# A change to a kernel

A Trainium2 kernel in raw Bass. Each change is traced through the code before it is run; then its result is given, and at the end why.

## The inputs

The reference program's inputs, by name, type and shape:

~~~text
x: float32 [2, 1024, 256]
fside_Bx1x1024x16_0: float32 [2, 1, 256, 16]
cond_1024: float32 [2, 256]
L0_cond_W: float32 [256, 256]
L0_cond_fc_bias: float32 [256]
L0_ffn_router_weight: float32 [256, 16]
L0_ffn_gate_up_proj: float32 [16, 256, 256]
L0_ffn_gate_up_proj_bias: float32 [16, 256]
L0_ffn_down_proj: float32 [16, 128, 256]
L0_ffn_down_proj_bias: float32 [16, 256]
~~~

## The kernel

This version passes the check below. Parts that the changes do not touch are left out, as marked.

~~~python
import concourse.bass as bass
from concourse import mybir
from contextlib import ExitStack
FP32 = mybir.dt.float32
FP32R = mybir.dt.float32r
BF16 = mybir.dt.bfloat16
U32 = mybir.dt.uint32
I32 = mybir.dt.int32
ALU = mybir.AluOpType
ACT = mybir.ActivationFunctionType
AX = mybir.AxisListType
ALPHA, LIMIT = 1.702, 7.0
SIG_MAX = 0.9999933036
def adaln_moe_ffn(nc, x, fside, cond, cond_w, fc_bias, router_w, gate_up, gate_up_bias, down, down_bias, out):
    P = 128
    B, S, H = x.shape
    R = fside.shape[3]
    E, _, F2 = gate_up.shape
    INTER = F2 // 2
    TOPK = 2
    T = B * S
    NT = T // P
    HC = H // P
    GT = 4
    NG = NT // GT
    GPB = NG // B
    MAX_BLOCKS = T * TOPK // P + E - 1
    PAIRS_IN_BODY = 4
    RING = 2 * PAIRS_IN_BODY
    ITERS = -(-MAX_BLOCKS // RING)
    NB = ITERS * RING
    REGION = T + P
    XROWS = E * REGION + P
    WE = 2
    WARM0, WARM_GAP, WARM1, WARM2, WARM3 = 11, 10, 16, 4, 24
    PARTS = ("hi", "lo")
    SPLIT_AT = (0, WE, 3 * WE, 5 * WE, E)
    SPLIT_AFTER = [range(SPLIT_AT[g], SPLIT_AT[g + 1], WE) for g in range(NG)]
    RW = H + 1
    SKIP = T * TOPK
    E1 = E + 1
    x_v = x.rearrange("b (t p) h -> p (b t) h", p=P)
    out_v = out.rearrange("b (t p) h -> p (b t) h", p=P)
    xs = nc.dram_tensor("dispatched", (XROWS, RW), FP32, kind="Internal").ap()
    rs = nc.dram_tensor("pair_results", (T * TOPK, H), FP32, kind="Internal").ap()
    rs_v = rs.rearrange("(k t p) h -> p k t h", p=P, k=TOPK)
    ctx = ExitStack()
    with ctx:
        def sb(name, shape, dt=FP32):
            return ctx.enter_context(nc.sbuf_tensor(name, shape, dt))
        def sem(name):
            return ctx.enter_context(nc.semaphore(name))
# ... lines 53 to 58 left out
        wd_raw = sb("wd_raw", [P, E * H])
        wgu = {"hi": sb("wgu_hi", [P, E * HC * F2], FP32R), "lo": wgu_raw[:, :].bitcast(FP32R)}
        wd = {"hi": sb("wd_hi", [P, E * H], FP32R), "lo": wd_raw[:, :].bitcast(FP32R)}
        braw = sb("braw", [E, 2, F2])
        bsplit = {part: sb(f"bsplit_{part}", [E, 2, F2], FP32R) for part in PARTS}
        db3 = sb("db3", [3 * E, H], FP32R)
        brow = sb("brow", [2, E * F2], FP32R)
        ones_rf = sb("ones_rf", [2, P])
        ones_r = sb("ones_r", [2, P], FP32R)
        ident = sb("ident", [P, P])
        tri = sb("tri", [P, P], BF16)
        trif = sb("trif", [E1, E1])
        ones_b = sb("ones_b", [P, P], BF16)
        ones_f = sb("ones_f", [E1, P])
        iota_e = sb("iota_e", [P, E])
        ebase = sb("ebase", [P, E])
        iota_blk = sb("iota_blk", [E1, NB])
        iota_cnt = sb("iota_cnt", [E1, NT])
        ecol = sb("ecol", [E1, 4])
        pad = sb("pad", [P, RW])
        room = sb("room", [P, 4, 2 * 2 * INTER])
        w_nat = room[:, 0, :].rearrange("p (c i) -> p c i", c=HC)
        fsT = room[0:R, 1, :].rearrange("r (b h) -> r b h", b=B)
        fsTs = room[0:R, 2, :].rearrange("r (b h) -> r b h", b=B)
        wT = sb("wT", [P, HC, H])
        weff = sb("weff", [P, B, HC, H])
        cbias = sb("cbias", [P, B, HC])
# ... lines 86 to 110 left out
        rowat = sb("rowat", [E1, NB])
        rowown = sb("rowown", [E1, NB])
        table = sb("table", [1, 2, NB], I32)
        yg = sb("yg", [P, RING, RW])
        idx = sb("idx", [P, RING], U32)
        ygT = {part: sb(f"ygT_{part}", [P, 2, 2, HC, P], FP32R) for part in PARTS}
        sig, up1, gup, act = (room[:, n, :].rearrange("p (b j f) -> p b j f", b=2, j=2) for n in range(4))
        actT = {part: sb(f"actT_{part}", [P, 2, 2, P], FP32R) for part in PARTS}
        res = sb("res", [P, RING, H])
        xT = yg[:, :, :].rearrange("p a b -> p (a b)")[:, 0:2 * HC * GT * P].rearrange(
            "p (b c s) -> p b c s", b=2, c=HC)
        scoreT = [ygT[part][0:3 * E].rearrange("e a b c s -> e (a b c s)") for part in PARTS]
        yT = res[:, :, :].rearrange("p a b -> p (a b)").rearrange("p (b c s) -> p b c s", b=2, c=HC)
        def second(t):
            return yg[:, t, 0:H] if t < RING else res[:, t - RING, :]
        bank = [ctx.enter_context(nc.psum_tensor(f"bank{i}", [P, 512], FP32)) for i in range(8)]
        s_ident0 = sem("s_ident0")
        s_ident = sem("s_ident")
        s_const = sem("s_const")
# ... lines 130 to 134 left out
        s_router_in = sem("s_router_in")
        s_x = [sem(f"s_x{g}") for g in range(NG)]
        s_w = [sem(f"s_w{n}") for n in range(E // WE)]
        s_whi = sem("s_whi")
        s_wlo = sem("s_wlo")
        s_bsplit = sem("s_bsplit")
        s_brow = sem("s_brow")
        s_db3 = sem("s_db3")
        s_ones_r = sem("s_ones_r")
        s_wT_ps = sem("s_wT_ps")
        s_wT = sem("s_wT")
        s_side_ps = sem("s_side_ps")
        s_eb = sem("s_eb")
        s_prefill = sem("s_prefill")
        s_fsT_ps = sem("s_fsT_ps")
# ... lines 150 to 172 left out
        s_table = sem("s_table")
        s_yg = [sem(f"s_yg{u}") for u in range(PAIRS_IN_BODY)]
        s_ygT_ps = sem("s_ygT_ps")
        s_yhi = sem("s_yhi")
        s_ylo = sem("s_ylo")
        s_gu = sem("s_gu")
        s_sig = sem("s_sig")
        s_act = sem("s_act")
        s_actT_ps = sem("s_actT_ps")
        s_ahi = sem("s_ahi")
        s_alo = sem("s_alo")
        s_dn = sem("s_dn")
        s_res = sem("s_res")
        s_stored = [sem(f"s_stored{u}") for u in range(PAIRS_IN_BODY)]
        s_idx = sem("s_idx")
        s_dv = sem("s_dv")
# ... lines 189 to 200 left out
        cond_ps = [bank[2 + c] for c in range(HC)]
        lg_ps = bank[4][:, 0:GT * E].rearrange("p (t e) -> p t e", t=GT)
        rank_ps = bank[5][:, 0:GT * E].rearrange("p (t e) -> p t e", t=GT)
        yn_ps = [bank[6 + i][:, :].rearrange("p (t h) -> p t h", t=2) for i in range(2)]
        scoreT_ps = [bank[g][0:3 * E, :] for g in range(NG)]
        db_ps = [bank[n][:, :].rearrange("p (t h) -> p t h", t=2) for n in (6, 7, 0, 1, 2, 3, 6, 7)]
        ygT_ps = [bank[i][:, :].rearrange("p (j c s) -> p j c s", j=2, c=HC) for i in range(2)]
        gu_ps = [bank[2 + i][:, :].rearrange("p (j f) -> p j f", j=2) for i in range(2)]
        actT_ps = [bank[4 + i][:, 0:2 * P].rearrange("p (j s) -> p j s", j=2) for i in range(2)]
        dn_ps = [bank[6 + i][:, :].rearrange("p (j h) -> p j h", j=2) for i in range(2)]
        block = ctx.enter_context(nc.Block())
        def need(eng, semaphore, value):
            if not isinstance(value, int) or value > 0:
                eng.wait_ge(semaphore, value)
        def table_values(engine, row, start, n, top_value):
            return nc.values_load_multi_w_load_instructions(
                table[0:1, row, bass.ds(start, n)], engines=[engine], min_val=0, max_val=top_value,
                skip_runtime_bounds_check_because="the table's rows and experts come from counts that sum to "
                                                  "the number of pairs, whatever the inputs")[1]
        halves = [[range(t, t + GT // 2) for t in (g * GT, g * GT + GT // 2)] for g in range(NG)]
        def first_choices_placed(engine, g):
            for h in range(2):
                engine.wait_ge(s_first[g][h], 16 * GT // 2)
        def xT_copies(g, c):
            return g * HC + c + (1 if g == 0 and c == 0 else 0)
        def earlier(i, u, n):
            return (i, u - n) if u >= n else (i - 1, u - n + PAIRS_IN_BODY)
        @block.sync
        def _(sp):
            sp.dma_start(fs_nat[:, :, :, :], fside.rearrange("b a (c p) r -> p (b a) c r", p=P)).then_inc(s_side_in, 16)
            sp.dma_start(w_nat[:, :, :], cond_w.rearrange("(c p) i -> p c i", p=P)).then_inc(s_w_in, 16)
            def load_x(g):
                sp.dma_start(x_sb[:, g * GT:(g + 1) * GT, :], x_v[:, g * GT:(g + 1) * GT, :]).then_inc(s_x[g], 16)
            load_x(0)
            sp.dma_start(fcb[:, :], fc_bias.rearrange("(c p) -> p c", p=P),
                         allow_slow_non_contiguous=True).then_inc(s_bias_in, 16)
            for b in range(B):
                sp.dma_start(cnd[:, b, :], cond[b, :].rearrange("(c p) -> p c", p=P),
                             allow_slow_non_contiguous=True).then_inc(s_bias_in, 16)
            load_x(1)
            sp.dma_start(rw[:, :, :], router_w.rearrange("(c p) e -> p c e", p=P)).then_inc(s_router_in, 16)
# ... lines 242 to 245 left out
            def load_weights(e):
                gu, dn = slice(e * HC * F2, (e + WE) * HC * F2), slice(e * H, (e + WE) * H)
                sp.dma_start(wgu_raw[:, gu].rearrange("p (e c f) -> p (e c) f", c=HC, f=F2),
                             gate_up[e:e + WE, :, :].rearrange("e (c p) f -> p (e c) f", p=P)).then_inc(s_w[e // WE], 16)
                sp.dma_start(wd_raw[:, dn].rearrange("p (e h) -> p e h", h=H),
                             down[e:e + WE, :, :].rearrange("e p h -> p e h")).then_inc(s_w[e // WE], 16)
            def prefill(e, n):
                sp.dma_start(xs[e * REGION:(e + n) * REGION, :].rearrange("(e r) c -> r e c", r=REGION)[0:P, :, :],
                             pad[:, :].unsqueeze(1).broadcast_to([P, n, RW])).then_inc(s_prefill, 16)
            for e in range(0, 4 * WE, WE):
                load_weights(e)
            sp.wait_ge(s_pad, 2)
            prefill(0, E // 4)
            first_choices_placed(sp, 0)
            load_weights(4 * WE)
            prefill(E // 4, E // 4)
            sp.wait_ge(s_bsplit, 2)
            for row, part in enumerate(PARTS):
                sp.dma_start(brow[row:row + 1, :].bitcast(FP32).rearrange("a (e f) -> a e f", e=E),
                             bsplit[part][:, 0, :].bitcast(FP32)).then_inc(s_brow, 16)
            for n, part in enumerate(("hi", "lo", "hi")):
                sp.dma_start(db3[n * E:(n + 1) * E, :].bitcast(FP32),
                             bsplit[part][:, 1, :].bitcast(FP32)).then_inc(s_db3, 16)
            first_choices_placed(sp, 1)
            for e in range(5 * WE, 7 * WE, WE):
                load_weights(e)
# ... lines 272 to 278 left out
            def load_blocks(i, rows=None):
                rows = rows or table_values(mybir.EngineType.SP, 0, i * RING, RING, XROWS - P)
                for r in range(RING):
                    if r % 2 == 0:
                        need(sp, s_idx, (i - 1) * PAIRS_IN_BODY + r // 2 + 1)
                    sp.dma_start(yg[:, r, :], xs[bass.ds(rows[r], P), :]).then_inc(s_yg[r // 2], 16)
            sp.wait_ge(s_table, 1)
            rows = table_values(mybir.EngineType.SP, 0, 0, RING, XROWS - P)
            sp.wait_ge(s_prefill, 16 * 5)
# ... lines 288 to 299 left out
        def _(pool):
            nc.gpsimd.memset(ident[:, :], 0.0).then_inc(s_ident0, 1)
            pool.wait_ge(s_ident0, 1)
            nc.gpsimd.affine_select(out=ident[:, :], in_=ident[:, :], compare_op=ALU.not_equal, fill=1.0,
                                    base=0, pattern=[[-1, P]], channel_multiplier=1).then_inc(s_ident, 1)
            nc.gpsimd.memset(pad[:, 0:H], 0.0).then_inc(s_pad, 1)
            nc.gpsimd.iota(pad[:, H:RW].bitcast(I32), pattern=[[0, 1]], base=SKIP, channel_multiplier=0).then_inc(s_pad, 1)
            nc.gpsimd.memset(tri[:, :], 1.0).then_inc(s_const, 1)
            nc.gpsimd.memset(trif[:, :], 1.0).then_inc(s_const, 1)
            nc.gpsimd.memset(ones_b[:, :], 1.0).then_inc(s_const, 1)
            nc.gpsimd.memset(ones_f[:, :], 1.0).then_inc(s_const, 1)
            nc.gpsimd.memset(ecol[:, :], 0.0).then_inc(s_const, 1)
            nc.gpsimd.memset(ones_rf[:, :], 1.0).then_inc(s_const, 1)
            nc.gpsimd.iota(iota_e[:, :], pattern=[[1, E]], base=0, channel_multiplier=0,
                           allow_small_or_imprecise_dtypes=True).then_inc(s_const, 1)
            nc.gpsimd.iota(ebase[:, :], pattern=[[REGION, E]], base=P, channel_multiplier=0,
                           allow_small_or_imprecise_dtypes=True).then_inc(s_const, 1)
            nc.gpsimd.iota(iota_blk[:, :], pattern=[[1, NB]], base=0, channel_multiplier=0,
                           allow_small_or_imprecise_dtypes=True).then_inc(s_const, 1)
            nc.gpsimd.iota(iota_cnt[:, :], pattern=[[P, NT]], base=0, channel_multiplier=0,
                           allow_small_or_imprecise_dtypes=True).then_inc(s_const, 1)
            pool.wait_ge(s_const, 10)
            nc.gpsimd.affine_select(out=tri[:, :], in_=tri[:, :], compare_op=ALU.is_gt, fill=0.0,
                                    base=0, pattern=[[1, P]], channel_multiplier=-1).then_inc(s_const, 1)
            nc.gpsimd.affine_select(out=trif[:, :], in_=trif[:, :], compare_op=ALU.is_gt, fill=0.0,
                                    base=0, pattern=[[1, E1]], channel_multiplier=-1).then_inc(s_const, 1)
            nc.gpsimd.iota(ecol[:, 0:1], pattern=[[0, 1]], base=0, channel_multiplier=REGION,
                           allow_small_or_imprecise_dtypes=True).then_inc(s_const, 1)
            nc.gpsimd.affine_select(out=ecol[:, 1:2], in_=ecol[:, 1:2], compare_op=ALU.is_ge, fill=float(P),
                                    base=-E, pattern=[[0, 1]], channel_multiplier=1).then_inc(s_const, 1)
            nc.gpsimd.iota(ecol[:, 2:3], pattern=[[0, 1]], base=0, channel_multiplier=1,
                           allow_small_or_imprecise_dtypes=True).then_inc(s_const, 1)
            nc.gpsimd.affine_select(out=ecol[:, 3:4], in_=ecol[:, 3:4], compare_op=ALU.is_gt, fill=float(NB),
                                    base=E, pattern=[[0, 1]], channel_multiplier=-1).then_inc(s_const, 1)
            pool.wait_ge(s_const, 16)
            nc.gpsimd.affine_select(out=ecol[:, 2:3], in_=ecol[:, 2:3], compare_op=ALU.is_gt, fill=0.0,
                                    base=E, pattern=[[0, 1]], channel_multiplier=-1).then_inc(s_const, 1)
            nc.gpsimd.iota(yrow[:, :, H].bitcast(I32), pattern=[[P, NT]], base=0,
                           channel_multiplier=1).then_inc(s_dest, 1)
            def scatter(ts, k, done):
                for t in ts:
                    nc.gpsimd.indirect_dma_start(
                        out=xs, out_offset=bass.IndirectOffsetOnAxis(ap=slot[:, t, k:k + 1], axis=0),
                        in_=yrow[:, t, :], in_offset=None).then_inc(done, 16)
            pool.wait_ge(s_dest, 1)
            for g in range(NG):
                pool.wait_ge(s_slot, g + 1)
                for h in range(2):
                    pool.wait_ge(s_yn, 2 * g + h + 1)
                    scatter(halves[g][h], 0, s_first[g][h])
                for h in range(2):
                    pool.wait_ge(s_first[g][h], 16 * GT // 2)
                    dest = yrow[:, halves[g][h].start:halves[g][h].stop, H].bitcast(I32)
                    nc.gpsimd.tensor_scalar(dest, dest, float(T), None, ALU.add).then_inc(s_dest, 1)
                    pool.wait_ge(s_dest, 2 * g + h + 2)
                    scatter(halves[g][h], 1, s_second)
            last_row = pool.to_reg(T * TOPK - 1)
            pairs_wanted = pool.alloc_register("pairs_wanted")
            pool.reg_mov(pairs_wanted, 0)
            def store_blocks():
                for s in range(RING):
                    if s % 2 == 0:
                        pool.reg_add(pairs_wanted, pairs_wanted, 1)
                    pool.wait_ge(s_dest, 2 * NG + 1)
                    pool.wait_ge(s_res, pairs_wanted)
                    nc.gpsimd.indirect_dma_start(
                        out=rs, out_offset=bass.IndirectOffsetOnAxis(ap=idx[:, s:s + 1], axis=0),
                        in_=res[:, s, :], in_offset=None,
                        bounds_check=last_row, oob_is_err=False).then_inc(s_stored[s // 2], 16)
            with pool.Fori(0, ITERS):
                store_blocks()
        @block.scalar
        def _(act_e):
            act_e.preload_act_table(ACT.Gelu)
            act_e.wait_ge(s_fsT_ps, 1)
            nc.scalar.activation(fsT[:, :, :], bank[4][0:R, :].rearrange("r (b h) -> r b h", b=B),
                                 ACT.Copy).then_inc(s_fsT, 1)
            act_e.wait_ge(s_wT_ps, 1)
            nc.scalar.activation(wT[:, :, :], bank[5][:, :].rearrange("p (c h) -> p c h", c=HC),
                                 ACT.Copy).then_inc(s_wT, 1)
            act_e.wait_ge(s_xT_ps, HC)
            nc.scalar.activation(xT[:, 0, 1, :], xT_ps[1][:, :], ACT.Copy).then_inc(s_xT_act, 1)
            act_e.wait_ge(s_cbias, 1)
            for g in range(NG):
                for oc in range(HC):
                    act_e.wait_ge(s_cond, g * HC + oc + 1)
                    if g >= 2 and oc == 0:
                        act_e.wait_ge(s_yn_ps, 2 * (g - 1))
                    nc.scalar.activation(yT[:, g % 2, oc, :], cond_ps[oc][:, :], ACT.Gelu,
                                         bias=cbias[:, g // GPB, oc:oc + 1]).then_inc(s_yT, 1)
                for h in range(2):
                    act_e.wait_ge(s_yn_ps, 2 * g + h + 1)
                    t = g * GT + 2 * h
                    nc.scalar.activation(yrow[:, t:t + 2, 0:H], yn_ps[h], ACT.Copy).then_inc(s_yn, 1)
                if g == NG - 1:
                    act_e.wait_ge(s_ldif, 1)
                    nc.scalar.activation(score[:, 0, :], ldif[:, :], ACT.Sigmoid).then_inc(s_score, 1)
                    nc.scalar.activation(score[:, 1, :], ldif[:, :], ACT.Sigmoid, scale=-1.0).then_inc(s_score, 1)
                for e in SPLIT_AFTER[g]:
                    act_e.wait_ge(s_w[e // WE], 32)
                    gu, dn = slice(e * HC * F2, (e + WE) * HC * F2), slice(e * H, (e + WE) * H)
                    nc.scalar.activation(wgu["hi"][:, gu], wgu_raw[:, gu], ACT.Copy).then_inc(s_whi, 1)
                    nc.scalar.activation(wd["hi"][:, dn], wd_raw[:, dn], ACT.Copy).then_inc(s_whi, 1)
            for g in range(NG):
                act_e.wait_ge(s_scoreT_ps, g + 1)
                nc.scalar.activation(scoreT[g // 2][:, g % 2 * GT * P:(g % 2 + 1) * GT * P], scoreT_ps[g],
                                     ACT.Copy).then_inc(s_scoreT, 1)
            def y_hi(p, u):
                act_e.wait_ge(s_ygT_ps, p + 1)
                need(act_e, s_gu, p - 1)
                nc.scalar.activation(ygT["hi"][:, u % 2], ygT_ps[u % 2], ACT.Copy).then_inc(s_yhi, 1)
            def act_hi(p, u):
                act_e.wait_ge(s_actT_ps, p + 1)
                need(act_e, s_dn, p - 1)
                nc.scalar.activation(actT["hi"][:, u % 2], actT_ps[u % 2], ACT.Copy).then_inc(s_ahi, 1)
            def sigmoid(p, u):
                act_e.wait_ge(s_gu, p + 1)
                need(act_e, s_act, p - 1)
                nc.scalar.activation(sig[:, u % 2], gu_ps[u % 2][:, :, 0:F2:2], ACT.Sigmoid,
                                     scale=ALPHA).then_inc(s_sig, 1)
            def copy_res(i, u):
                act_e.wait_ge(s_dn, i * PAIRS_IN_BODY + u + 1)
                nc.scalar.activation(res[:, 2 * u:2 * u + 2, :], dn_ps[u % 2], ACT.Copy).then_inc(s_res, 1)
            def copy_index(i, u):
                need(act_e, s_stored[u], 32 * i)
                nc.scalar.copy(idx[:, 2 * u:2 * u + 2], yg[:, 2 * u:2 * u + 2, H].bitcast(U32)).then_inc(s_idx, 1)
            def experts(i, first=False, last=False):
                for u in range(PAIRS_IN_BODY):
                    p = i * PAIRS_IN_BODY + u
                    if not (last and u == PAIRS_IN_BODY - 1):
                        y_hi(p + 1, u + 1)
                    sigmoid(p, u)
                    if not (first and u == 0):
                        act_hi(p - 1, u - 1)
                    copy_index(i, u)
                    if not (first and u <= 1):
                        copy_res(*earlier(i, u, 2))
            y_hi(0, 0)
            experts(0, first=True)
            with act_e.Fori(1, ITERS - 1) as i:
                experts(i)
            experts(ITERS - 1, last=True)
# ... lines 442 to 444 left out
            for t in range(0, NT, 2):
                act_e.wait_ge(s_sum, t + 2)
                act_e.dma_start(out_v[:, t:t + 2, :], x_sb[:, t:t + 2, :]).then_inc(s_out, 16)
            act_e.wait_ge(s_out, 16 * NT // 2)
        @block.tensor
        def _(pe):
            def warm_up(n, spare):
                for _ in range(n):
                    nc.tensor.transpose(spare[:, 0:P], ident[:, :], ident[:, :])
# ... lines 454 to 467 left out
            def side_product(b):
                pe.wait_ge(s_fsT, 2)
                for ic in range(HC):
                    last = nc.tensor.matmul(bank[6 + b][:, ic * H:(ic + 1) * H], fsTs[:, b, ic * P:(ic + 1) * P],
                                            fsT[:, b, :], start=True, stop=True)
                last.then_inc(s_side_ps, 1)
            def transpose_x(g):
                pe.wait_ge(s_x[g], 16)
                for c in range(HC):
                    if g == 1 and c == 1:
                        pe.wait_ge(s_xT_act, 1)
                    elif g >= 1:
                        pe.wait_ge(s_xT, xT_copies(g - 1, c))
                    for q in range(GT):
                        last = nc.tensor.transpose(xT_ps[c][:, q * P:(q + 1) * P],
                                                   x_sb[:, g * GT + q, c * P:(c + 1) * P], ident[:, :])
                    last.then_inc(s_xT_ps, 1)
            def cond_product(g):
                pe.wait_ge(s_xT, xT_copies(g, HC - 1))
                if g == 0:
                    pe.wait_ge(s_xT_act, 1)
                for oc in range(HC):
                    if g >= 1:
                        pe.wait_ge(s_yT, (g - 1) * HC + oc + 1)
                    for ic in range(HC):
                        last = nc.tensor.matmul(cond_ps[oc][:, :], weff[:, g // GPB, ic, oc * P:(oc + 1) * P],
                                                xT[:, g % 2, ic, :], start=(ic == 0), stop=(ic == HC - 1))
                    last.then_inc(s_cond, 1)
            def logits(g):
                pe.wait_ge(s_yT, (g + 1) * HC)
                if g >= 1:
                    pe.wait_ge(s_lg, g)
                for q in range(GT):
                    for c in range(HC):
                        last = nc.tensor.matmul(lg_ps[:, q, :], yT[:, g % 2, c, q * P:(q + 1) * P], rw[:, c, :],
                                                start=(c == 0), stop=(c == HC - 1))
                last.then_inc(s_lg_ps, 1)
            def y_by_token(g):
                for h in range(2):
                    if g >= 1:
                        pe.wait_ge(s_yn, 2 * (g - 1) + h + 1)
                    for j in range(2):
                        q = 2 * h + j
                        for c in range(HC):
                            last = nc.tensor.transpose(yn_ps[h][:, j, c * P:(c + 1) * P],
                                                       yT[:, g % 2, c, q * P:(q + 1) * P], ident[:, :])
                    last.then_inc(s_yn_ps, 1)
# ... lines 515 to 531 left out
            side_product(1)
            pe.wait_ge(s_weff, 1)
            cond_product(0)
            transpose_x(1)
            pe.wait_ge(s_router_in, 16)
            pe.wait_ge(s_weff, B)
            pe.wait_ge(s_const, 17)
            for g in range(NG):
                logits(g)
                y_by_token(g)
                if g < NG - 1:
                    warm_up(WARM_GAP, bank[3])
                ranks(g)
                if g + 1 < NG:
# ... lines 546 to 553 left out
            pe.wait_ge(s_nblk, 1)
            nc.tensor.matmul(bank[5][0:E1, 136:137], trif[:, :], nblk[:, :], start=True, stop=True).then_inc(s_pre, 1)
            pe.wait_ge(s_dense, 1)
            for t in range(NT):
                last = nc.tensor.transpose(scoreT_ps[t // GT][:, (t % GT) * P:(t % GT + 1) * P], dense3[:, t, :, :],
                                           ident[:, :])
                if t % GT == GT - 1:
                    last.then_inc(s_scoreT_ps, 1)
            pe.wait_ge(s_own, 1)
            nc.tensor.matmul(bank[5][0:1, 144:144 + NB], ones_f[:, 0:1], rowown[:, :], start=True, stop=True)
            nc.tensor.matmul(bank[5][0:1, 208:208 + NB], ecol[:, 2:3], owner[:, :],
                             start=True, stop=True).then_inc(s_tab_ps, 1)
            warm_up(WARM1, bank[4])
            pe.wait_ge(s_db3, 48)
            pe.wait_ge(s_yn, 2 * NG)
            pe.wait_ge(s_scoreT, NG)
            for k in range(NT // 2):
                if k >= 6:
                    pe.wait_ge(s_db, k - 5)
                for t in range(2 * k, 2 * k + 2):
                    last = nc.tensor.matmul(db_ps[k][:, t % 2, :], scoreT[t // RING][:, t % RING * P:(t % RING + 1) * P], db3[:, :],
                                            start=True, stop=True)
                last.then_inc(s_db_ps, 1)
            pe.wait_ge(s_table, 1)
            owners = table_values(mybir.EngineType.PE, 1, 0, RING, E - 1)
            pe.wait_ge(s_wlo, E // WE)
            pe.wait_ge(s_brow, 32)
            pe.wait_ge(s_ones_r, 1)
            warm_up(WARM3, bank[4])
            pe.wait_ge(s_db, NT // 2 - 2)
            TERMS = (("hi", "hi"), ("hi", "lo"), ("lo", "hi"))
            def transpose_y(i, u):
                pe.wait_ge(s_yg[u], 32 * i + 32)
                for j in range(2):
                    for c in range(HC):
                        last = nc.tensor.transpose(ygT_ps[u % 2][:, j, c, :], yg[:, 2 * u + j, c * P:(c + 1) * P],
                                                   ident[:, :])
                last.then_inc(s_ygT_ps, 1)
            def gate_up_product(i, u, owners):
                pe.wait_ge(s_ylo, i * PAIRS_IN_BODY + u + 1)
                for j in range(2):
                    e = owners[j]
                    o = gu_ps[u % 2][:, j, :]
                    for c in range(HC):
                        for n, (yp, wp) in enumerate(TERMS):
                            nc.tensor.matmul(o, ygT[yp][:, u % 2, j, c, :],
                                             wgu[wp][:, bass.ds(e * (HC * F2) + c * F2, F2)],
                                             start=(c == 0 and n == 0), stop=False)
                    last = nc.tensor.matmul(o, ones_r[:, :], brow[:, bass.ds(e * F2, F2)], start=False, stop=True)
                last.then_inc(s_gu, 1)
            def transpose_act(i, u):
                pe.wait_ge(s_act, i * PAIRS_IN_BODY + u + 1)
                for j in range(2):
                    last = nc.tensor.transpose(actT_ps[u % 2][:, j, :], act[:, u % 2, j, :], ident[:, :])
                last.then_inc(s_actT_ps, 1)
            def down_product(i, u, owners):
                p = i * PAIRS_IN_BODY + u
                pe.wait_ge(s_alo, p + 1)
                need(pe, s_res, p - 1)
                for j in range(2):
                    e = owners[j]
                    o = dn_ps[u % 2][:, j, :]
                    for n, (ap, wp) in enumerate(TERMS):
                        last = nc.tensor.matmul(o, actT[ap][:, u % 2, j, :], wd[wp][:, bass.ds(e * H, H)],
                                                start=(n == 0), stop=(n == len(TERMS) - 1))
                last.then_inc(s_dn, 1)
            def experts(i, owners=None, first=False, last=False):
                end = PAIRS_IN_BODY - 1
                back = 0 if first else 4
                owners = owners or table_values(mybir.EngineType.PE, 1, i * RING - back, RING + back, E - 1)
                for u in range(PAIRS_IN_BODY):
                    if u < end:
                        transpose_y(i, u + 1)
                    elif not last:
                        transpose_y(i + 1, 0)
                    at = back + 2 * u
                    gate_up_product(i, u, owners[at:at + 2])
                    if not (first and u == 0):
                        transpose_act(*earlier(i, u, 1))
                    if first and u == 2:
                        pe.wait_ge(s_db, NT // 2)
                    if not (first and u <= 1):
                        down_product(*earlier(i, u, 2), owners[at - 4:at - 2])
# ... lines 637 to 647 left out
        def _(dve):
            own_steps = [0]
            def after(ins):
                own_steps[0] += 1
                ins.then_inc(s_v, 1)
                dve.wait_ge(s_v, own_steps[0])
            dve.wait_ge(s_fsT, 1)
            nc.vector.tensor_scalar(fsTs[:, :, :], fsT[:, :, :], 1.0 / (H * R), None, ALU.mult).then_inc(s_fsT, 1)
            def add_side(b):
                dve.wait_ge(s_side_ps, b + 1)
                dve.wait_ge(s_wT, 1)
                nc.vector.tensor_tensor(weff[:, b, :, :], bank[6 + b][:, :].rearrange("p (c h) -> p c h", c=HC),
                                        wT[:, :, :], ALU.add).then_inc(s_weff, 1)
            def split_biases():
                dve.wait_ge(s_eb, 32)
                ups = braw[:, 0, 1:F2:2]
                after(nc.vector.tensor_scalar(ups, ups, 1.0, None, ALU.add))
                nc.vector.tensor_copy(bsplit["hi"][:, :, :], braw[:, :, :]).then_inc(s_bsplit, 1)
                dve.wait_ge(s_bsplit, 1)
                nc.vector.tensor_tensor(bsplit["lo"][:, :, :], braw[:, :, :], bsplit["hi"][:, :, :].bitcast(FP32),
                                        ALU.subtract).then_inc(s_bsplit, 1)
                nc.vector.tensor_copy(ones_r[:, :], ones_rf[:, :]).then_inc(s_ones_r, 1)
            def split_weights(experts):
                for e in experts:
                    dve.wait_ge(s_whi, 2 * (e // WE + 1))
                    gu, dn = slice(e * HC * F2, (e + WE) * HC * F2), slice(e * H, (e + WE) * H)
                    nc.vector.tensor_tensor(wgu["lo"][:, gu], wgu_raw[:, gu], wgu["hi"][:, gu].bitcast(FP32),
                                            ALU.subtract)
                    nc.vector.tensor_tensor(wd["lo"][:, dn], wd_raw[:, dn], wd["hi"][:, dn].bitcast(FP32),
                                            ALU.subtract).then_inc(s_wlo, 1)
            def copy_xT(g):
                for c in range(HC if g else 1):
                    dve.wait_ge(s_xT_ps, g * HC + c + 1)
                    if g >= 2:
                        dve.wait_ge(s_cond, (g - 1) * HC)
                    nc.vector.tensor_copy(xT[:, g % 2, c, :], xT_ps[c][:, :]).then_inc(s_xT, 1)
            def choose(g):
# ... lines 685 to 700 left out
                with nc.allow_low_precision("counts up to 8 are exact"):
                    nc.vector.tensor_reduce(gsum[:, g, :], multi[:, :, :].rearrange("p t e -> p e t"),
                                            axis=AX.X, op=ALU.add).then_inc(s_gsum, 1)
            def place(g):
                ts = slice(g * GT, (g + 1) * GT)
                dve.wait_ge(s_rank, g + 1)
                after(nc.vector.tensor_tensor(rbase[:, :, :], rank_ps,
                                              ebase[:, :].unsqueeze(1).broadcast_to([P, GT, E]), ALU.add))
                after(nc.vector.tensor_tensor(prod[:, :, :, :], mask[:, :, :, :],
                                              rbase[:, :, :].unsqueeze(2).broadcast_to([P, GT, TOPK, E]), ALU.mult))
                with nc.allow_low_precision("row numbers are integers below 2^24"):
                    nc.vector.tensor_reduce(slot[:, ts, :], prod[:, :, :, :], axis=AX.X, op=ALU.add).then_inc(s_slot, 1)
            add_side(0)
            copy_xT(0)
            dve.wait_ge(s_bias_in, 16 * (1 + B))
            for b in range(B):
                last = nc.vector.tensor_tensor(cbias[:, b, :], cnd[:, b, :], fcb[:, :], ALU.add)
            last.then_inc(s_cbias, 1)
            add_side(1)
            dve.wait_ge(s_const, 17)
            nc.vector.memset(multi[:, :, :], 0.0).then_inc(s_dv, 1)
            dve.wait_ge(s_dv, 1)
            copy_xT(1)
            for g in range(NG):
                choose(g)
                place(g)
# ... lines 727 to 736 left out
            after(nc.vector.tensor_reduce(nblk[:, :], over[:, :], axis=AX.X, op=ALU.add))
            nc.vector.tensor_tensor(nblk[:, :], nblk[:, :], ecol[:, 3:4], ALU.add).then_inc(s_nblk, 1)
            every = [P, NT, TOPK, E]
            after(nc.vector.tensor_tensor(chosen[:, :, :, :], topi[:, :, 0:TOPK].unsqueeze(3).broadcast_to(every),
# ... lines 741 to 763 left out
            nc.vector.scalar_tensor_tensor(rowown[:, :], rowat[:, :], -1.0, owner[:, :],
                                           ALU.mult, ALU.mult).then_inc(s_own, 1)
            split_weights(late[1:2])
            dve.wait_ge(s_tab_ps, 1)
            after(nc.vector.tensor_copy(table[0:1, 0, :], bank[5][0:1, 144:144 + NB]))
            nc.vector.tensor_copy(table[0:1, 1, :], bank[5][0:1, 208:208 + NB]).then_inc(s_table, 1)
            split_weights(late[2:])
            for k in range(NT // 2):
                dve.wait_ge(s_db_ps, k + 1)
                xk = x_sb[:, 2 * k:2 * k + 2, :]
                nc.vector.tensor_tensor(xk, xk, db_ps[k], ALU.add).then_inc(s_db, 1)
            def y_lo(p, u):
                dve.wait_ge(s_yhi, p + 1)
                nc.vector.tensor_tensor(ygT["lo"][:, u % 2], ygT_ps[u % 2], ygT["hi"][:, u % 2].bitcast(FP32),
                                        ALU.subtract).then_inc(s_ylo, 1)
            def act_lo(p, u):
                dve.wait_ge(s_ahi, p + 1)
                nc.vector.tensor_tensor(actT["lo"][:, u % 2], actT_ps[u % 2], actT["hi"][:, u % 2].bitcast(FP32),
                                        ALU.subtract).then_inc(s_alo, 1)
            def activate(p, u):
                b = u % 2
                dve.wait_ge(s_sig, p + 1)
                nc.vector.tensor_scalar(up1[:, b], gu_ps[b][:, :, 1:F2:2], 1.0 - LIMIT, 1.0 + LIMIT,
                                        ALU.max, ALU.min).then_inc(s_dv, 1)
                dve.wait_ge(s_dv, 2 * p + 2)
                need(dve, s_actT_ps, p - 1)
                nc.vector.scalar_tensor_tensor(gup[:, b], gu_ps[b][:, :, 0:F2:2], LIMIT, up1[:, b],
                                               ALU.min, ALU.mult).then_inc(s_dv, 1)
                dve.wait_ge(s_dv, 2 * p + 3)
                nc.vector.scalar_tensor_tensor(act[:, b], sig[:, b], SIG_MAX, gup[:, b],
                                               ALU.min, ALU.mult).then_inc(s_act, 1)
            def experts(i, first=False, last=False):
                for u in range(PAIRS_IN_BODY):
                    p = i * PAIRS_IN_BODY + u
                    if not (last and u == PAIRS_IN_BODY - 1):
                        y_lo(p + 1, u + 1)
                    activate(p, u)
                    if not (first and u == 0):
                        act_lo(p - 1, u - 1)
            y_lo(0, 0)
            experts(0, first=True)
            with dve.Fori(1, ITERS - 1) as i:
                experts(i)
            experts(ITERS - 1, last=True)
            act_lo(ITERS * PAIRS_IN_BODY - 1, PAIRS_IN_BODY - 1)
            for g in range(NG):
# ... lines 810 to 820 left out
_INS = ["x", "fside_Bx1x1024x16_0", "cond_1024", "L0_cond_W", "L0_cond_fc_bias", "L0_ffn_router_weight",
        "L0_ffn_gate_up_proj", "L0_ffn_gate_up_proj_bias", "L0_ffn_down_proj", "L0_ffn_down_proj_bias"]
def kernel(**inputs):
# ... lines 824 to 828 left out
    for name in _INS:
        a = np.ascontiguousarray(inputs[name])
        arrays[f"in_{name}"] = a
        args.append(nc.dram_tensor(f"in_{name}", a.shape, mybir.dt.from_np(a.dtype), kind="ExternalInput").ap())
    shape = inputs["x"].shape
    out = nc.dram_tensor("out", shape, FP32, kind="ExternalOutput").ap()
# ... lines 835 to 838 left out
~~~

## The check

Each version is built for the chip and then run in the instruction-level simulator with its race detector on. The run must end, and the outputs must be finite and agree with the reference within bounds. A version can fail by a data race, a semaphore race, a deadlock, NaN or inf, wrong values, a read of memory that it has not written, or a refusal by the build. The simulator fills memory that was never written with NaN and refuses most reads of bytes that still belong to an earlier tile.

## Change 1, to the kernel above

~~~diff
--- before.py
+++ after.py
@@ -1,3 +1,4 @@
+import math
 import concourse.bass as bass
 from concourse import mybir
 from contextlib import ExitStack
@@ -10,7 +11,7 @@
 ACT = mybir.ActivationFunctionType
 AX = mybir.AxisListType
 ALPHA, LIMIT = 1.702, 7.0
-SIG_MAX = 0.9999933036
+GLU_MAX = LIMIT / (1.0 + math.exp(-ALPHA * LIMIT))
 def adaln_moe_ffn(nc, x, fside, cond, cond_w, fc_bias, router_w, gate_up, gate_up_bias, down, down_bias, out):
     P = 128
     B, S, H = x.shape
@@ -32,7 +33,7 @@
     REGION = T + P
     XROWS = E * REGION + P
     WE = 2
-    WARM0, WARM_GAP, WARM1, WARM2, WARM3 = 11, 10, 16, 4, 24
+    WARM0, WARM_GAP, WARM2, WARM3 = 11, 10, 4, 24
     PARTS = ("hi", "lo")
     SPLIT_AT = (0, WE, 3 * WE, 5 * WE, E)
     SPLIT_AFTER = [range(SPLIT_AT[g], SPLIT_AT[g + 1], WE) for g in range(NG)]
@@ -62,9 +63,8 @@
         braw = sb("braw", [E, 2, F2])
         bsplit = {part: sb(f"bsplit_{part}", [E, 2, F2], FP32R) for part in PARTS}
         db3 = sb("db3", [3 * E, H], FP32R)
-        brow = sb("brow", [2, E * F2], FP32R)
-        ones_rf = sb("ones_rf", [2, P])
-        ones_r = sb("ones_r", [2, P], FP32R)
+        pick = sb("pick", [E, E], FP32R)
+        gu_bias = sb("gu_bias", [P, E * F2])
         ident = sb("ident", [P, P])
         tri = sb("tri", [P, P], BF16)
         trif = sb("trif", [E1, E1])
@@ -76,7 +76,7 @@
         iota_cnt = sb("iota_cnt", [E1, NT])
         ecol = sb("ecol", [E1, 4])
         pad = sb("pad", [P, RW])
-        room = sb("room", [P, 4, 2 * 2 * INTER])
+        room = sb("room", [P, 3, 2 * 2 * INTER])
         w_nat = room[:, 0, :].rearrange("p (c i) -> p c i", c=HC)
         fsT = room[0:R, 1, :].rearrange("r (b h) -> r b h", b=B)
         fsTs = room[0:R, 2, :].rearrange("r (b h) -> r b h", b=B)
@@ -114,7 +114,8 @@
         yg = sb("yg", [P, RING, RW])
         idx = sb("idx", [P, RING], U32)
         ygT = {part: sb(f"ygT_{part}", [P, 2, 2, HC, P], FP32R) for part in PARTS}
-        sig, up1, gup, act = (room[:, n, :].rearrange("p (b j f) -> p b j f", b=2, j=2) for n in range(4))
+        glu, up1, act = (room[:, n, :].rearrange("p (b j f) -> p b j f", b=2, j=2) for n in range(3))
+        gub = sb("gub", [P, 2, 2, F2])
         actT = {part: sb(f"actT_{part}", [P, 2, 2, P], FP32R) for part in PARTS}
         res = sb("res", [P, RING, H])
         xT = yg[:, :, :].rearrange("p a b -> p (a b)")[:, 0:2 * HC * GT * P].rearrange(
@@ -138,9 +139,11 @@
         s_whi = sem("s_whi")
         s_wlo = sem("s_wlo")
         s_bsplit = sem("s_bsplit")
-        s_brow = sem("s_brow")
         s_db3 = sem("s_db3")
-        s_ones_r = sem("s_ones_r")
+        s_pick = sem("s_pick")
+        s_gu_bias_ps = sem("s_gu_bias_ps")
+        s_gu_bias = sem("s_gu_bias")
+        s_gub = sem("s_gub")
         s_wT_ps = sem("s_wT_ps")
         s_wT = sem("s_wT")
         s_side_ps = sem("s_side_ps")
@@ -176,7 +179,7 @@
         s_yhi = sem("s_yhi")
         s_ylo = sem("s_ylo")
         s_gu = sem("s_gu")
-        s_sig = sem("s_sig")
+        s_glu = sem("s_glu")
         s_act = sem("s_act")
         s_actT_ps = sem("s_actT_ps")
         s_ahi = sem("s_ahi")
@@ -204,6 +207,7 @@
         yn_ps = [bank[6 + i][:, :].rearrange("p (t h) -> p t h", t=2) for i in range(2)]
         scoreT_ps = [bank[g][0:3 * E, :] for g in range(NG)]
         db_ps = [bank[n][:, :].rearrange("p (t h) -> p t h", t=2) for n in (6, 7, 0, 1, 2, 3, 6, 7)]
+        gu_bias_ps = [bank[4 + i] for i in range(2)]
         ygT_ps = [bank[i][:, :].rearrange("p (j c s) -> p j c s", j=2, c=HC) for i in range(2)]
         gu_ps = [bank[2 + i][:, :].rearrange("p (j f) -> p j f", j=2) for i in range(2)]
         actT_ps = [bank[4 + i][:, 0:2 * P].rearrange("p (j s) -> p j s", j=2) for i in range(2)]
@@ -260,9 +264,6 @@
             load_weights(4 * WE)
             prefill(E // 4, E // 4)
             sp.wait_ge(s_bsplit, 2)
-            for row, part in enumerate(PARTS):
-                sp.dma_start(brow[row:row + 1, :].bitcast(FP32).rearrange("a (e f) -> a e f", e=E),
-                             bsplit[part][:, 0, :].bitcast(FP32)).then_inc(s_brow, 16)
             for n, part in enumerate(("hi", "lo", "hi")):
                 sp.dma_start(db3[n * E:(n + 1) * E, :].bitcast(FP32),
                              bsplit[part][:, 1, :].bitcast(FP32)).then_inc(s_db3, 16)
@@ -309,7 +310,6 @@
             nc.gpsimd.memset(ones_b[:, :], 1.0).then_inc(s_const, 1)
             nc.gpsimd.memset(ones_f[:, :], 1.0).then_inc(s_const, 1)
             nc.gpsimd.memset(ecol[:, :], 0.0).then_inc(s_const, 1)
-            nc.gpsimd.memset(ones_rf[:, :], 1.0).then_inc(s_const, 1)
             nc.gpsimd.iota(iota_e[:, :], pattern=[[1, E]], base=0, channel_multiplier=0,
                            allow_small_or_imprecise_dtypes=True).then_inc(s_const, 1)
             nc.gpsimd.iota(ebase[:, :], pattern=[[REGION, E]], base=P, channel_multiplier=0,
@@ -318,7 +318,7 @@
                            allow_small_or_imprecise_dtypes=True).then_inc(s_const, 1)
             nc.gpsimd.iota(iota_cnt[:, :], pattern=[[P, NT]], base=0, channel_multiplier=0,
                            allow_small_or_imprecise_dtypes=True).then_inc(s_const, 1)
-            pool.wait_ge(s_const, 10)
+            pool.wait_ge(s_const, 9)
             nc.gpsimd.affine_select(out=tri[:, :], in_=tri[:, :], compare_op=ALU.is_gt, fill=0.0,
                                     base=0, pattern=[[1, P]], channel_multiplier=-1).then_inc(s_const, 1)
             nc.gpsimd.affine_select(out=trif[:, :], in_=trif[:, :], compare_op=ALU.is_gt, fill=0.0,
@@ -331,7 +331,7 @@
                            allow_small_or_imprecise_dtypes=True).then_inc(s_const, 1)
             nc.gpsimd.affine_select(out=ecol[:, 3:4], in_=ecol[:, 3:4], compare_op=ALU.is_gt, fill=float(NB),
                                     base=E, pattern=[[0, 1]], channel_multiplier=-1).then_inc(s_const, 1)
-            pool.wait_ge(s_const, 16)
+            pool.wait_ge(s_const, 15)
             nc.gpsimd.affine_select(out=ecol[:, 2:3], in_=ecol[:, 2:3], compare_op=ALU.is_gt, fill=0.0,
                                     base=E, pattern=[[0, 1]], channel_multiplier=-1).then_inc(s_const, 1)
             nc.gpsimd.iota(yrow[:, :, H].bitcast(I32), pattern=[[P, NT]], base=0,
@@ -404,6 +404,10 @@
                 act_e.wait_ge(s_scoreT_ps, g + 1)
                 nc.scalar.activation(scoreT[g // 2][:, g % 2 * GT * P:(g % 2 + 1) * GT * P], scoreT_ps[g],
                                      ACT.Copy).then_inc(s_scoreT, 1)
+            for n in range(E // 2):
+                act_e.wait_ge(s_gu_bias_ps, n + 1)
+                nc.scalar.activation(gu_bias[:, 2 * n * F2:2 * (n + 1) * F2], gu_bias_ps[n % 2][:, :],
+                                     ACT.Copy).then_inc(s_gu_bias, 1)
             def y_hi(p, u):
                 act_e.wait_ge(s_ygT_ps, p + 1)
                 need(act_e, s_gu, p - 1)
@@ -412,11 +416,11 @@
                 act_e.wait_ge(s_actT_ps, p + 1)
                 need(act_e, s_dn, p - 1)
                 nc.scalar.activation(actT["hi"][:, u % 2], actT_ps[u % 2], ACT.Copy).then_inc(s_ahi, 1)
-            def sigmoid(p, u):
-                act_e.wait_ge(s_gu, p + 1)
+            def gelu_sigmoid(p, u):
+                act_e.wait_ge(s_gub, p + 1)
                 need(act_e, s_act, p - 1)
-                nc.scalar.activation(sig[:, u % 2], gu_ps[u % 2][:, :, 0:F2:2], ACT.Sigmoid,
-                                     scale=ALPHA).then_inc(s_sig, 1)
+                nc.scalar.activation(glu[:, u % 2], gub[:, u % 2, :, 0:F2:2],
+                                     ACT.Gelu_apprx_sigmoid).then_inc(s_glu, 1)
             def copy_res(i, u):
                 act_e.wait_ge(s_dn, i * PAIRS_IN_BODY + u + 1)
                 nc.scalar.activation(res[:, 2 * u:2 * u + 2, :], dn_ps[u % 2], ACT.Copy).then_inc(s_res, 1)
@@ -428,9 +432,9 @@
                     p = i * PAIRS_IN_BODY + u
                     if not (last and u == PAIRS_IN_BODY - 1):
                         y_hi(p + 1, u + 1)
-                    sigmoid(p, u)
                     if not (first and u == 0):
                         act_hi(p - 1, u - 1)
+                    gelu_sigmoid(p, u)
                     copy_index(i, u)
                     if not (first and u <= 1):
                         copy_res(*earlier(i, u, 2))
@@ -535,7 +539,7 @@
             transpose_x(1)
             pe.wait_ge(s_router_in, 16)
             pe.wait_ge(s_weff, B)
-            pe.wait_ge(s_const, 17)
+            pe.wait_ge(s_const, 16)
             for g in range(NG):
                 logits(g)
                 y_by_token(g)
@@ -563,7 +567,18 @@
             nc.tensor.matmul(bank[5][0:1, 144:144 + NB], ones_f[:, 0:1], rowown[:, :], start=True, stop=True)
             nc.tensor.matmul(bank[5][0:1, 208:208 + NB], ecol[:, 2:3], owner[:, :],
                              start=True, stop=True).then_inc(s_tab_ps, 1)
-            warm_up(WARM1, bank[4])
+            pe.wait_ge(s_pick, 1)
+            pe.wait_ge(s_table, 1)
+            for n in range(E // 2):
+                if n >= 2:
+                    pe.wait_ge(s_gu_bias, n - 1)
+                for j in range(2):
+                    e = 2 * n + j
+                    for part in PARTS:
+                        last = nc.tensor.matmul(gu_bias_ps[n % 2][:, j * F2:(j + 1) * F2],
+                                                pick[:, e:e + 1].broadcast_to([E, P]), bsplit[part][:, 0, :],
+                                                start=(part == "hi"), stop=(part == "lo"))
+                last.then_inc(s_gu_bias_ps, 1)
             pe.wait_ge(s_db3, 48)
             pe.wait_ge(s_yn, 2 * NG)
             pe.wait_ge(s_scoreT, NG)
@@ -577,8 +592,6 @@
             pe.wait_ge(s_table, 1)
             owners = table_values(mybir.EngineType.PE, 1, 0, RING, E - 1)
             pe.wait_ge(s_wlo, E // WE)
-            pe.wait_ge(s_brow, 32)
-            pe.wait_ge(s_ones_r, 1)
             warm_up(WARM3, bank[4])
             pe.wait_ge(s_db, NT // 2 - 2)
             TERMS = (("hi", "hi"), ("hi", "lo"), ("lo", "hi"))
@@ -596,10 +609,10 @@
                     o = gu_ps[u % 2][:, j, :]
                     for c in range(HC):
                         for n, (yp, wp) in enumerate(TERMS):
-                            nc.tensor.matmul(o, ygT[yp][:, u % 2, j, c, :],
-                                             wgu[wp][:, bass.ds(e * (HC * F2) + c * F2, F2)],
-                                             start=(c == 0 and n == 0), stop=False)
-                    last = nc.tensor.matmul(o, ones_r[:, :], brow[:, bass.ds(e * F2, F2)], start=False, stop=True)
+                            last = nc.tensor.matmul(o, ygT[yp][:, u % 2, j, c, :],
+                                                    wgu[wp][:, bass.ds(e * (HC * F2) + c * F2, F2)],
+                                                    start=(c == 0 and n == 0),
+                                                    stop=(c == HC - 1 and n == len(TERMS) - 1))
                 last.then_inc(s_gu, 1)
             def transpose_act(i, u):
                 pe.wait_ge(s_act, i * PAIRS_IN_BODY + u + 1)
@@ -666,7 +679,7 @@
                 dve.wait_ge(s_bsplit, 1)
                 nc.vector.tensor_tensor(bsplit["lo"][:, :, :], braw[:, :, :], bsplit["hi"][:, :, :].bitcast(FP32),
                                         ALU.subtract).then_inc(s_bsplit, 1)
-                nc.vector.tensor_copy(ones_r[:, :], ones_rf[:, :]).then_inc(s_ones_r, 1)
+                nc.vector.tensor_copy(pick[:, :], ident[0:E, 0:E]).then_inc(s_pick, 1)
             def split_weights(experts):
                 for e in experts:
                     dve.wait_ge(s_whi, 2 * (e // WE + 1))
@@ -717,7 +730,7 @@
                 last = nc.vector.tensor_tensor(cbias[:, b, :], cnd[:, b, :], fcb[:, :], ALU.add)
             last.then_inc(s_cbias, 1)
             add_side(1)
-            dve.wait_ge(s_const, 17)
+            dve.wait_ge(s_const, 16)
             nc.vector.memset(multi[:, :, :], 0.0).then_inc(s_dv, 1)
             dve.wait_ge(s_dv, 1)
             copy_xT(1)
@@ -780,26 +793,32 @@
                 dve.wait_ge(s_ahi, p + 1)
                 nc.vector.tensor_tensor(actT["lo"][:, u % 2], actT_ps[u % 2], actT["hi"][:, u % 2].bitcast(FP32),
                                         ALU.subtract).then_inc(s_alo, 1)
+            def add_bias(p, u, owners):
+                dve.wait_ge(s_gu, p + 1)
+                for j in range(2):
+                    last = nc.vector.tensor_tensor(gub[:, u % 2, j, :], gu_ps[u % 2][:, j, :],
+                                                   gu_bias[:, bass.ds(owners[j] * F2, F2)], ALU.add)
+                last.then_inc(s_gub, 1)
             def activate(p, u):
                 b = u % 2
-                dve.wait_ge(s_sig, p + 1)
-                nc.vector.tensor_scalar(up1[:, b], gu_ps[b][:, :, 1:F2:2], 1.0 - LIMIT, 1.0 + LIMIT,
+                dve.wait_ge(s_gub, p + 1)
+                nc.vector.tensor_scalar(up1[:, b], gub[:, b, :, 1:F2:2], 1.0 - LIMIT, 1.0 + LIMIT,
                                         ALU.max, ALU.min).then_inc(s_dv, 1)
-                dve.wait_ge(s_dv, 2 * p + 2)
+                dve.wait_ge(s_dv, p + 2)
+                dve.wait_ge(s_glu, p + 1)
                 need(dve, s_actT_ps, p - 1)
-                nc.vector.scalar_tensor_tensor(gup[:, b], gu_ps[b][:, :, 0:F2:2], LIMIT, up1[:, b],
-                                               ALU.min, ALU.mult).then_inc(s_dv, 1)
-                dve.wait_ge(s_dv, 2 * p + 3)
-                nc.vector.scalar_tensor_tensor(act[:, b], sig[:, b], SIG_MAX, gup[:, b],
+                nc.vector.scalar_tensor_tensor(act[:, b], glu[:, b], GLU_MAX, up1[:, b],
                                                ALU.min, ALU.mult).then_inc(s_act, 1)
             def experts(i, first=False, last=False):
+                owners = table_values(mybir.EngineType.DVE, 1, i * RING, RING, E - 1)
                 for u in range(PAIRS_IN_BODY):
                     p = i * PAIRS_IN_BODY + u
                     if not (last and u == PAIRS_IN_BODY - 1):
                         y_lo(p + 1, u + 1)
-                    activate(p, u)
+                    add_bias(p, u, owners[2 * u:2 * u + 2])
                     if not (first and u == 0):
                         act_lo(p - 1, u - 1)
+                    activate(p, u)
             y_lo(0, 0)
             experts(0, first=True)
             with dve.Fori(1, ITERS - 1) as i:
~~~

### Trace

1. The diff, hunk by hunk.
 - `SIG_MAX` gives way to `GLU_MAX`, and `WARM1` goes.
 - `brow`, `ones_rf` and `ones_r` go. `pick` [E, E] and `gu_bias` [P, E*F2] come.
 - `room` drops from four slots to three. `glu`, `up1`, `act` take slots 0, 1, 2, and `gub` [P, 2, 2, F2] is new.
 - `s_brow`, `s_ones_r` go. `s_pick`, `s_gu_bias_ps`, `s_gu_bias`, `s_gub` come, and `s_sig` becomes `s_glu`.
 - `gu_bias_ps` is a new name for banks 4 and 5.
 - SP loses the `brow` DMAs. Pool loses one memset, and the `s_const` thresholds drop by one.
 - ACT gains E//2 copies to `gu_bias`, and `gelu_sigmoid` moves behind `act_hi`.
 - PE loses `warm_up(WARM1, bank[4])` and the bias matmul of each product. It gains a bias loop on banks 4 and 5, and two waits go.
 - DVE writes `pick`, gains `add_bias`, reads owners from `table`, and drops `gup`.

2. `s_const`. The first group is now tri, trif, ones_b, ones_f, ecol, iota_e, ebase, iota_blk, iota_cnt: 9. Six more make 15, and the last affine_select makes 16. The waits of 9, 15 and 16 match.

3. Sizes. `bank` viewed with t=2 as h gives H=256 and HC=2. `gu_ps` gives F2=256, so INTER=128. `db_ps` has eight entries, so NT=16. `SPLIT_AT` and `load_weights(range(5*WE, 7*WE))` are consistent with E=16. Space: `gu_bias` costs 16384 bytes per partition, as `brow` did. `gub` adds 4096 and `pick` 64, while `room` gives back 2048 and the two ones tiles 1024. The growth is 1088 bytes. Allocations are left out, so no total can be formed.

4. `room` aliasing. Is `act` in slot 2 written over live `fsTs`? PE reads `fsTs` in `side_product`, and DVE waits `s_side_ps` up to 2 in `add_side(1)` long before. `glu` in slot 0 is written by ACT where `sig` was. `up1` keeps slot 1. Nothing stale remains.

5. `pick`. DVE copies `ident[0:E, 0:E]`. Its first wait is `s_fsT`, which comes after ACT's wait on PE's `s_fsT_ps`. The PE lines that would show its wait on `s_ident` are left out. PE waits `s_pick`, an increment on a DVE instruction behind the one that writes `bsplit["lo"]`. The Trainium skill, in "PSUM — Partial Sum Buffer", calls VectorE's queue strict FIFO, and "VectorE: DVE Perf Modes" describes a flush after each op. Moreover PE also waits `s_table`, far later in DVE's stream. This operand is ready.

6. The bias matmul. Stationary `pick[:, e:e+1]` broadcast is [16, 128], moving is [16, 256], output [128, 256] in half a bank. The j=1 `start` clears bits over the bank, but group j=0 has ended, and data survives. Column e of the identity selects row e, so each partition gets hi + lo of expert e. The values are right.

7. Banks 4 and 5 before the loop. DVE reads the table rows from bank 5, and its second copy increments `s_table`. PE's new `wait_ge(s_table, 1)` covers that and the older DVE reads of `lg_ps` and `rank_ps`.

8. The loop itself, eight trips. n=0 writes bank 4, n=1 bank 5. n=2 waits `s_gu_bias` >= 1, so copy 0 is finished. A middle trip, n=5, waits >= 4, so copy 3 is out of bank 5. The last, n=7, waits >= 6, so copies 0 to 5 are finished. Copies 6 (bank 4) and 7 (bank 5) are covered by no PE wait inside the loop.

9. What writes banks 4 and 5 next on PE? After the loop come `s_db3`, `s_yn`, `s_scoreT`, then the db products on banks 6, 7, 0 to 3, 6, 7, then `s_table`, the owner loads, `pe.wait_ge(s_wlo, E // WE)`, and `warm_up(WARM3, bank[4])`. That runs 24 transposes into `spare[:, 0:P]` of bank 4. Does some wait carry ACT's copy 6?
 - `s_scoreT` >= NG comes from ACT copies issued before the first bias copy.
 - `s_yn` is earlier still on ACT.
 - `s_db` >= up to 2 comes from DVE adds, which wait `s_db_ps` from PE.
 - `s_wlo` comes from `split_weights`, which waits `s_whi`, incremented by ACT before the scoreT copies.
 - `s_db3` comes from SP after `s_bsplit`.
 None depends on ACT having read bank 4 for n=6. The `s_db` wait for NT//2 - 2 stands behind the warm-up and is DVE's too.

10. The clash: PE writes columns 0 to 127 of bank 4 while ACT reads columns 0 to 511 of it for experts 12 and 13, with no order between them. The transposes would also replace bias with identity if ACT ran late. Timing may well separate them, since the db products lie between, but a late ACT is not excluded by any semaphore. The skill's PSUM page demands a semaphore guard per bank and quadrant for a TensorE write against a ScalarE read. The `WARM_GAP` warm-ups into bank 3 follow `logits`' wait on `s_yT`, so they are ordered; this one is not.

11. Bank 5 copy 7. `transpose_act` for pair 1 writes bank 5 after `s_act` >= 2, which follows `s_glu` from ACT, behind copy 7. That one closes.

12. DVE reading `gu_bias`: it has no wait on `s_gu_bias`, but `y_lo(0, 0)` waits `s_yhi`, incremented by ACT's `y_hi` behind all eight copies in a FIFO queue. DVE's own read of `table` follows `s_db_ps`, which PE raises after waiting `s_table`. Both are ordered.

13. The steady loop for pair p. `gub` is overwritten by `add_bias(p + 2)`; ACT's read is covered by `s_glu` >= p+1 in `activate(p)`, DVE's read by `s_dv`. One increment per pair on top of the memset gives `s_dv` = p+2: 2 at p=0, 26 at p=24, 49 at p=47. `glu` is guarded by `s_act` >= p-1, `act` by `s_actT_ps` >= p-1. `gate_up_product(p + 2)` follows `transpose_act(p)`, which waits `s_act` >= p+1 and so DVE's read of `gu_ps`.

14. Deadlock. gate_up(p) → add_bias(p); transpose_act(p-1) → act_hi(p-1) → act_lo(p-1) and gelu(p) → activate(p) → transpose_act(p). Each edge points forward, so the engines do not block.

15. Values. x·sigmoid(1.702x) stays below GLU_MAX for x < 7 and rises beyond, so `min` with GLU_MAX equals clamping x at 7. The up bias still carries its 1.0. Values hold if ACT wins the race.

16. Weighing. The one open fault is bank 4: ACT's copy 6 against the third warm-up, unordered on the printed lines. A detector that goes by ordering should report it before any wrong number appears. The forecast is a data race; the remaining doubt is whether timing-separated accesses escape it.

Verdict before the run: it fails with a data race (chance of passing: 17 in 100).

### Result

The version failed with a data race.

~~~text
PsumBankConflict: PSUM bank conflict (core 0): PE WRITE(bank4) and the earlier Activation READ(bank4) both use PSUM bank 4, partitions 0-31, and nothing orders them: the earlier instruction is Activation instruction #48 and engine PE is only synchronized with Activation instructions through #47.
Prior Instruction I-552 : ACT Activation wait:S[s_gu_bias_ps]>=7 out=[dt.float32@gu_bias_set+3072:[[4096, 128], [1, 512]]] in=[dt.float32@bank4_set:[[512, 128], [1, 512]], 0, 1, 0] func=ActivationFunctionType.Copy  update:S[s_gu_bias]++1
Current Instruction I-1101 :  PE Matmult wait:S[s_wlo]>=8 out=[dt.float32@bank4_set:[[512, 128], [1, 128]]] in=[dt.float32@ident_set:[[128, 128], [1, 128]], dt.float32@ident_set:[[128, 128], [1, 128]]] start_tensor_calc=True stop_tensor_calc=True is_transpose=True tile_size=(128, 128) tile_position=(0, 0) 
~~~

## Trying a fix

Steps 8 to 10 found this. Activation READ #48, I-552, is the copy for n=6, waiting `s_gu_bias_ps` >= 7. The PE WRITE, I-1101, waiting `s_wlo` >= 8, belongs to `warm_up(WARM3, bank[4])`. PE knows Activation only through #47; it must wait for the last copies.

~~~diff
--- before.py
+++ after.py
@@ -593,4 +593,5 @@
             owners = table_values(mybir.EngineType.PE, 1, 0, RING, E - 1)
             pe.wait_ge(s_wlo, E // WE)
+            pe.wait_ge(s_gu_bias, E // 2)
             warm_up(WARM3, bank[4])
             pe.wait_ge(s_db, NT // 2 - 2)
~~~

With E=16, `s_gu_bias` >= 8 is its full count, so copies 6 and 7 have left banks 4 and 5 before the warm-up. Both copies need only `s_gu_bias_ps` and earlier ACT work, all fed by PE instructions already issued, so no cycle arises. No space is added. The remaining risk is the expert loop, not reached before: moved activations, `gub`, or an ordering hidden in left-out lines. Its printed counts hold, so a pass is likely. Chance of passing: 88 in 100.

The patched version passed the check.

The pass confirms the missing order as the fault, and the patch cures it. "it must wait for the last copies" asks for slightly more than bank 4 needs: `s_gu_bias` >= 7 covers copy 6, while 8 also holds the warm-up behind copy 7 out of bank 5, an overlap given up. The change is kept whole. One sentence of the try is too wide: the earlier ACT work is not all fed by PE, for it also waits on SP's `s_w` and on DVE's `s_cbias` and `s_ldif`. No cycle arises all the same, because PE has already waited `s_scoreT` >= NG, which ACT raises behind those waits. The patched version was not run on a chip.

## Why change 1 failed

The deciding rule, that accesses of two engines to one bank and quadrant must be ordered, is in the message and in the Trainium skill's "PSUM — Partial Sum Buffer". The same warm-up stood in the first kernel, where no late ACT copy read bank 4.

On a chip, by that page, an overlap raises `PSUM_COLLISION` and spoils the read, and a late copy would take identity for bias. Whether chip timing brings them together is not run.

The trace in hindsight. Steps 8 to 10 decided it: the lagging wait inside the loop, then the search of every later PE wait.

Step 13 is false in "26 at p=24, 49 at p=47". NT=16 gives T=2048, MAX_BLOCKS=47, ITERS=6, so there are 24 pairs: the last is p=23, with `s_dv` at 25.

Step 5 rested partly on left-out lines: PE's wait on `s_ident` and the call of `split_biases`. The patched version, which adds only the one wait, settles in the simulator the doubts over `pick`, `gu_bias` on DVE, deadlock and values.

To carry over. When a change gives PSUM banks to a new double-buffered loop, check that the last copies out of those banks, which the loop's own lagging wait does not cover, are ordered, by a wait or a chain of waits, before the next writer of each bank, warm-up transposes included.
